# A change to a kernel

A Trainium2 kernel in raw Bass. Each change is traced through the code before it is run; then its result is given, and at the end why.

## The inputs

From the reference program:

~~~python
kernel_name = 'mk_prb_d1_jaxref_r8_29ecdc'
_drawn_inputs = setup_inputs
def setup_inputs(seed: int=0):
    np.random.seed(seed)
    _w = jnp.asarray
    def _L0_attn_setup():
        import jax, jax.numpy as jnp
        import numpy as np
        B, T, C, H = (2, 256, 128, 16)
        D = C // H
        def _alibi_slopes(n_heads):
            return 2.0 ** (-(8.0 / n_heads) * jnp.arange(1, n_heads + 1, dtype=jnp.float32))
        key = jax.random.key(seed)
        k1, k2, k3 = jax.random.split(key, 3)
        return {'x': jax.random.normal(k1, (B, T, C), dtype=jnp.float32), 'w_attn': jax.random.normal(k2, (C, 3 * C), dtype=jnp.float32) * 0.02, 'b_attn': jnp.zeros((3 * C,), dtype=jnp.float32), 'w_proj': jax.random.normal(k3, (C, C), dtype=jnp.float32) * 0.02, 'b_proj': jnp.zeros((C,), dtype=jnp.float32)}
    _L0_attn_in = _L0_attn_setup()
    def _L0_ffn_setup():
        import jax, jax.numpy as jnp
        import numpy as np
        E, H, I = (8, 128, 512)
        B, S = (4, 256)
        key = jax.random.key(seed)
        k0, k1, k2, k3 = jax.random.split(key, 4)
        s = 0.02
        return {'hidden_states': jax.random.normal(k0, (B, S, H), dtype=jnp.float32), 'w1': jax.random.normal(k1, (E, H, I), dtype=jnp.float32) * s, 'b1': jnp.zeros((E, I), dtype=jnp.float32), 'w2': jax.random.normal(k2, (E, I, H), dtype=jnp.float32) * s, 'b2': jnp.zeros((E, H), dtype=jnp.float32), 'wr': jax.random.normal(k3, (H, E), dtype=jnp.float32) * s, 'br': jnp.zeros((E,), dtype=jnp.float32)}
    _L0_ffn_in = _L0_ffn_setup()
    _d = {'L0_attn_x': _L0_attn_in['x'], 'L0_attn_w_attn': _L0_attn_in['w_attn'], 'L0_attn_b_attn': _L0_attn_in['b_attn'], 'L0_attn_w_proj': _L0_attn_in['w_proj'], 'L0_attn_b_proj': _L0_attn_in['b_proj'], 'L0_ffn_w1': _L0_ffn_in['w1'], 'L0_ffn_b1': _L0_ffn_in['b1'], 'L0_ffn_w2': _L0_ffn_in['w2'], 'L0_ffn_b2': _L0_ffn_in['b2'], 'L0_ffn_wr': _L0_ffn_in['wr'], 'L0_ffn_br': _L0_ffn_in['br']}
    _x0 = _d['L0_attn_x']
    _d['L0_attn_x'] = jax.random.normal(jax.random.fold_in(jax.random.key(seed), 1), (8, 512, 128), dtype=_x0.dtype)
    del _x0
    return _d
def setup_inputs(seed=0):
    import zlib
    import numpy as np
    out = dict(_drawn_inputs(seed))
    spreads = {'L0_attn_b_attn': (0.0, 0.382),
     'L0_attn_b_proj': (0.0, 0.1),
     'L0_ffn_b1': (0.0, 0.631),
     'L0_ffn_b2': (0.0, 0.1),
     'L0_ffn_br': (0.0, 0.1)}
    factors = {'L0_attn_w_attn': 3.866}
    for name, (base, spread) in spreads.items():
        noise = np.random.default_rng([zlib.crc32(name.encode()), seed]).standard_normal(out[name].shape)
        drawn = base * np.exp(spread * noise) if base else spread * noise
        out[name] = jnp.asarray(drawn.astype(out[name].dtype))
    for name, factor in factors.items():
        out[name] = (out[name] * factor).astype(out[name].dtype)
    return out
~~~

## The kernel

This version passes the check below. Parts that the changes do not touch are left out, as marked.

~~~python
from contextlib import ExitStack
import concourse.bass as bass
from concourse import mybir
F32 = mybir.dt.float32
BF16 = mybir.dt.bfloat16
U16 = mybir.dt.uint16
U32 = mybir.dt.uint32
I32 = mybir.dt.int32
ALU = mybir.AluOpType
ACT = mybir.ActivationFunctionType
AX_X = mybir.AxisListType.X
P = 128
NB = 8
T = 512
C = 128
H = 16
D = C // H
TB = T // P
NT = NB * TB
E = 8
I = 512
IC = I // P
# ... lines 23 to 37 left out
HALF = 64
SLOTS = H // 2
G = 4
NG = H // G
GROUPS = NB * NG
VW = D + 1
# ... lines 44 to 48 left out
FIRST = {0: 0, 4: 1, 8: 2, 10: 3}
LAST = {3: 0, 7: 1, 9: 2, 11: 3}
# ... lines 51 to 60 stand in the diff
    return FFN_AT + 2 * b
def proj_at(b):
# ... lines 63 to 67 left out
def block_kernel(nc, x, w_attn, b_attn, w_proj, b_proj, w1, b1, w2, b2, wr, br,
                 c_ident, c_bf, c_stack_q, c_stack_k, out):
    with ExitStack() as ctx:
        def sb(name, shape, dt=F32):
            return ctx.enter_context(nc.sbuf_tensor(name, shape, dt))
        def sem(name):
            return ctx.enter_context(nc.semaphore(name))
# ... lines 75 to 77 left out
        xt = sb("xt", [P, NT, C])
        xn = sb("xn", [P, NT, C])
        xnT = sb("xnT", [P, NT * P])
# ... lines 81 to 101 left out
        wpj = sb("wpj", [P, C])
        wrt = sb("wrt", [P, E])
        brow = sb("brow", [1, 2 * C])
        brow2 = sb("brow2", [1, 2, C])
        bqk_s = sb("bqk_s", [P, 2])
        bvc = sb("bvc", [P, 1])
        bvr = sb("bvr", [P, P])
        bpb = sb("bpb", [P, C])
        brb = sb("brb", [P, E])
        b1r = sb("b1r", [E * IC, P])
# ... lines 112 to 119 left out
        rstd = sb("rstd", [P, NT])
        nmr = sb("nmr", [P, NT])
        eps = sb("eps", [P, 1])
        warm = sb("warm", [P, 1])
        tmp = wcur[:].rearrange("p r w -> p (r w)")
        lg, lg2, eqw, oh = (tmp[:, n * NT * E:(n + 1) * NT * E].rearrange("p (n e) -> p n e", e=E) for n in range(4))
# ... lines 126 to 137 left out
        ones_f = sb("ones_f", [P, E * NT])
# ... lines 139 to 146 left out
        slotf = sb("slotf", [P, NT])
        slot = sb("slot", [P, NT], U32)
# ... lines 149 to 151 left out
        ps = ctx.enter_context(nc.psum_tensor("ps", [P, 8, T], F32))
        S_BANK = (0, 2)
        ST_BANK = (4, 5)
# ... lines 155 to 161 stand in the diff
        wqkv_loaded, wrt_loaded = sem("wqkv_loaded"), sem("wrt_loaded")
        rows_loaded = [sem(f"rows_loaded{p}") for p in range(2)]
        w1_loaded = sem("w1_loaded")
        eps_made = sem("eps_made")
        nmr_done = sem("nmr_done")
        xn_act_done = sem("xn_act_done")
        logits_read = sem("logits_read")
        counts_read = sem("counts_read")
        pv_zeroed = sem("pv_zeroed")
        zero_made = sem("zero_made")
        zero_stored = sem("zero_stored")
        consts_made = sem("consts_made")
        masks_made = sem("masks_made")
        vt_made = sem("vt_made")
        iotas_made = sem("iotas_made")
# ... lines 177 to 181 left out
        xn_last_done = sem("xn_last_done")
        xnT_ps = sem("xnT_ps")
        xnT_done = sem("xnT_done")
        b1_ps = sem("b1_ps")
        b1_done = sem("b1_done")
        logits_ps = sem("logits_ps")
# ... lines 188 to 195 left out
        brow_loaded = sem("brow_loaded")
# ... lines 197 to 200 left out
        bv_ps = sem("bv_ps")
        bias_made = sem("bias_made")
# ... lines 203 to 213 left out
        qk_ps = sem("qk_ps")
        qk_copied = sem("qk_copied")
        qk_left = sem("qk_left")
# ... lines 217 to 227 left out
        guard_copied = sem("guard_copied")
# ... lines 229 to 246 left out
        N_SMALL, N_ROWS = 5, 4
# ... lines 248 to 267 left out
        def _(sp):
            def load_x(b):
                sp.dma_start(xt[:, TB * b:TB * (b + 1), :],
# ... lines 271 to 273 left out
            def load_rows(par):
                for e in range(2):
                    at = HALF * e
                    sp.dma_start(stack[at + N_PROD:at + N_SCORE, par, 0].bitcast(U16), cq[:, e]
                                 ).then_inc(rows_loaded[par], 16)
                    sp.dma_start(stack[at + N_PROD:at + N_STACK, par, 1].bitcast(U16),
                                 ck[0:N_STACK - N_PROD, e]).then_inc(rows_loaded[par], 16)
            for b in range(NB // 2):
                load_x(b)
# ... lines 283 to 293 stand in the diff
                    if b >= 2:
                        for q in range(2):
                            sp.wait_ge(stack_loaded[b % 2][q], 16 * LOADS * (b // 2))
                elif j == 1:
                    sp.wait_ge(qk_middle[s], b + 1)
                else:
                    sp.wait_ge(qk_split[s], b + 1)
                rows = [r for r, part in enumerate((PARTS_Q, PARTS_K)[s]) if part == j]
                step = rows[1] - rows[0] if len(rows) > 1 else 1
                sp.dma_start(parts_dram[b % 2, s, rows[0]:rows[-1] + 1:step].rearrange("r d e s t -> (d e s) r t"),
                             qkp[:, s, j, :].unsqueeze(1).broadcast_to([P, len(rows), T])
# ... lines 305 to 308 left out
            def load_stack(b, q):
                if b >= 2:
                    sp.wait_ge(st_ps, NC_ * (NG * (b - 2) + 2 * q + 2))
                for s in range(2):
                    sp.wait_ge(parts_stored[s], 16 * STORES * (b + 1))
                half = SLOTS // 2
                for s in range(2):
                    for e in range(2):
                        at = HALF * e
                        sp.dma_start(stack[at:at + N_PROD, b % 2, s, half * q:half * (q + 1)],
                                     parts_dram[b % 2, s, :, :, e, half * q:half * (q + 1)]
                                     .rearrange("r d s t -> (r d) s t")).then_inc(stack_loaded[b % 2][q], 16)
            def load_guard(n):
                sp.wait_ge(guard_copied, n + 1)
                par, g = (n // NG) % 2, n % NG
                for j in range(N_GUARD):
                    for e in range(2):
                        row = 2 * TB * (2 * j + e)
                        at = HALF * e + N_SCORE + j
                        sp.dma_start(stack[at:at + 1, par, 0, 2 * g:2 * g + 2, :],
                                     guard_p[row:row + 2 * TB, n % 2, :]).then_inc(guard_loaded[n % 2], 16)
            for j in range(3):
                for s in range(2):
# ... lines 332 to 346 stand in the diff
                             w2[e].rearrange("(i p) c -> p i c", p=P)).then_inc(w1_loaded, 16)
                sp.dma_start(wall[:, e, B2_AT:B2_AT + C], b2[e].partition_broadcast(P)).then_inc(w1_loaded, 16)
            def load_tile(q, r):
                if not first(q):
                    sp.wait_ge(xsT_ps, FR * (q - 1) + r + 1)
                sp.dma_start(xst[:, r, :], xs_dram[bass.ds((FR * q + r) * P, P), :]).then_inc(xs_loaded[r], 16)
            def experts():
                sp.wait_ge(scattered, 16 * NT)
# ... lines 355 to 361 stand in the diff
                if (g, c) == (0, 8) and b + 2 < NB:
                    store_parts(b + 2, 0)
                if (g, c) == (2, 2) and b + 2 < NB:
                    store_parts(b + 2, 1)
                if (g, c) == (2, 4) and b + 2 < NB:
                    load_stack(b + 2, 0)
                if (g, c) == (0, 1) and 0 < b and b + 1 < NB:
                    load_stack(b + 1, 1)
                for d in range(NB):
                    if (n, c) == ((add_at(d), 8) if proj_first(d) else (proj_at(d), 11)):
                        sp.wait_ge(ys_added, d + 1)
                        sp.wait_ge(proj_added, d + 1)
                        sp.dma_start(out[d].rearrange("(n p) c -> p n c", p=P),
                                     xt[:, TB * d:TB * (d + 1), :]).then_inc(out_stored[d % 2], 16)
            timeline(experts, io_at)
            for r in range(2):
# ... lines 378 to 386 stand in the diff
                act.wait_ge(qk_ps, 2 * b + s + 1)
                if b:
                    act.wait_ge(parts_stored[s], 16 * STORES * b)
                act.activation(qkp[:, s, 0, :], ps[:, bank, :], ACT.Identity, bias=bqk_s[:, s:s + 1]
                               ).then_inc(qk_copied, 1)
            def guard_copy(n, bank=MISC):
                act.wait_ge(guard_ps, n + 1)
                if n >= 2:
                    act.wait_ge(guard_loaded[n % 2], 16 * 2 * N_GUARD * (n // 2))
                act.copy(guard_p[0:4 * TB * N_GUARD, n % 2, :], ps[0:4 * TB * N_GUARD, bank, 0:P]).then_inc(guard_copied, 1)
            def deviation(b):
                act.wait_ge(stats_done, b + 1)
# ... lines 399 to 433 stand in the diff
                         ident_b[:, HALF * (1 - k):HALF * (2 - k)]).then_inc(masks_made, 1)
# ... lines 435 to 452 stand in the diff
            def tile_act(q, r):
                n = FR * q + r
# ... lines 455 to 457 left out
                act.copy(xsT[:, r, :], ps[:, r, 0:P]).then_inc(xsT_done, 1)
            def tile_gelu(q, r):
# ... lines 460 to 463 left out
                for i in range(IC):
                    act.activation(hid[:, r, i, :], ps[:, 3 + r, i * P:(i + 1) * P], ACT.Gelu,
                                   bias=wcur[:, r, B1_AT + i:B1_AT + i + 1]).then_inc(hid_done, 1)
# ... lines 467 to 474 left out
            def act_at(n, c):
                b, g = divmod(n, NG)
                if n < GROUPS:
# ... lines 478 to 482 left out
                    act.wait_ge(st_ps, NC_ * n + c + 1)
                    p = probs[:, P_AT[sb_]:P_AT[sb_] + G * w].rearrange("p (s e w) -> p e s w", s=2, e=2)
# ... lines 485 to 493 stand in the diff
                    y = n // 2 - 1
                    act.wait_ge(pv_done, TB * (2 * y + 2))
                    if y >= 2:
                        act.wait_ge(yT_back, y - 1)
                    act.copy(yTs[:, y % 2, :], ps[:, PV_BANK, :]).then_inc(yT_copied, 1)
                if (g, c) == (0, 5) and b + 2 < NB:
                    copy_qk(b + 2, 0)
                if (g, c) == (1, 9) and b + 2 < NB:
                    copy_qk(b + 2, 1)
                if (g, c) == (1, 5) and b:
# ... lines 504 to 506 left out
                    act.copy(yn2[:], ps[:, MISC, :]).then_inc(y2_copied, 1)
            timeline(experts, act_at)
        @block.vector
        def _(dve):
# ... lines 511 to 515 left out
            dve.memset(eps[:], EPS).then_inc(eps_made, 1)
            dve.memset(bef[:, 0:1], 0.0)
            dve.memset(ones_f[:], 1.0).then_inc(consts_made, 1)
            def statistics(b):
                dve.wait_ge(x_loaded[b], 16)
                for t in range(TB * b, TB * (b + 1)):
                    last = dve.bn_stats(bst[:, t, :], xt[:, t, :])
                then(last)
                for t in range(TB * b, TB * (b + 1)):
                    last = dve.bn_aggr(mv[:, t, :], bst[:, t, :])
                last.then_inc(stats_done, 1)
            def normalise(b):
                own = slice(TB * b, TB * (b + 1))
                dve.wait_ge(std_done, b + 1)
                dve.reciprocal(rstd[:, own], std[:, own]).then_inc(rstd_done, 1)
# ... lines 531 to 537 stand in the diff
            def split_qk(b, s, bank=MISC):
# ... lines 539 to 541 left out
                dve.scalar_tensor_tensor(qkr[:, s, :], ps[:, bank, :], bqk_s[:, s:s + 1], qkp[:, s, 0, :],
# ... lines 543 to 556 stand in the diff
            def route_onehot():
# ... lines 558 to 560 left out
            def route_second():
                then(dve.scalar_tensor_tensor(lg2, oh, -BIG, lg, ALU.mult, ALU.add))
                then(dve.tensor_reduce(mx2[:], lg2, AX_X, ALU.max))
                dve.tensor_tensor(dgap[:], mx2[:], mx1[:], ALU.subtract).then_inc(gap_done, 1)
            def route_counts():
                dve.wait_ge(count_ps, 1)
                counted = ps[:, MISC, :].rearrange("p (k n e) -> p k e n", k=2, e=E)
                then(dve.tensor_copy(cnt.rearrange("p (e n) -> p e n", e=E), counted[:, 1]))
                dve.tensor_copy(pre, counted[:, 0]).then_inc(counts_read, 1)
                dve.wait_ge(counts_read, 1)
            def route_sums():
# ... lines 572 to 575 left out
            def route_tiles():
# ... lines 577 to 581 left out
            def route_ranks():
# ... lines 583 to 585 left out
            def route_slots():
# ... lines 587 to 589 left out
            def route_experts():
# ... lines 591 to 595 left out
            def route_gate():
# ... lines 597 to 599 left out
            def copy_v(b, bank=MISC):
                dve.wait_ge(v_ps, b + 1)
                dst = vt[:, b % 2].rearrange("p n (y q m) w -> p (n y) q m w", q=2, m=G)
                src = ps[:, bank, :].rearrange("p (a q m d) -> p a q m d", q=2, m=G, d=D)
                for q in range(2):
                    last = dve.tensor_copy(dst[:, :, q, :, q * VW:q * VW + D], src[:, :, q])
                last.then_inc(v_done, 1)
            def row_max(n, u):
                tb, slots = UNITS[u]
                w = P * (tb + 1)
                k = len(slots)
                src = ps[:, S_BANK[u % 2]:S_BANK[u % 2] + 2, 0:k * w].rearrange("p e (s w) -> p e s w", s=k)
                if u == 0 and n >= 2:
                    dve.wait_ge(guard_parted, n - 1)
# ... lines 614 to 652 stand in the diff
                return dve.value_load(eidx[0:1, bass.ds(FR * q + r, 1)], min_val=0, max_val=E - 1)
# ... lines 654 to 656 left out
            def tile_y(q, r):
# ... lines 658 to 662 left out
                dve.tensor_tensor(yst[:, r, :], ps[:, r, P:P + C], wcur[:, r, B2_AT:B2_AT + C],
                                  ALU.add).then_inc(ye_done, 1)
# ... lines 665 to 675 left out
            def normal(y):
                src = ps[:, MISC, :].rearrange("p (n i r) -> p n i r", n=TB, i=G)[:, :, :, 0:V2].rearrange(
# ... lines 678 to 683 left out
                for q in range(2):
                    g = 2 * (y % 2) + q
                    last = dve.tensor_tensor(yn[:, :, G * D * g:G * D * (g + 1)]
                                             .rearrange("p n (i d) -> p n i d", i=G),
# ... lines 688 to 700 stand in the diff
                    split_qk(b + 2, 0)
                if (g, c) == (0, 10) and b:
                    normal(2 * b - 1)
                if (g, c) == (1, 7) and b:
# ... lines 705 to 708 left out
                    own = xt[:, TB * (b - 1):TB * b, :]
                    dve.tensor_tensor(own, ps[:, MISC, :].rearrange("p (n c) -> p n c", n=TB), own,
                                      ALU.add).then_inc(proj_added, 1)
                if (g, c) == (1, 10) and b + 2 < NB:
# ... lines 713 to 719 left out
        def _(pool):
# ... lines 721 to 723 left out
            pool.iota(jj[:], pattern=[[1, NST]], base=0, channel_multiplier=0,
                      allow_small_or_imprecise_dtypes=True).then_inc(iotas_made, 1)
# ... lines 726 to 729 left out
            pool.tensor_copy(wqk_dh[:, 1].rearrange("p (d e s) -> p d e s", e=2, s=SLOTS),
                             wqkv[:, C:2 * C].rearrange("p (s e d) -> p d e s", e=2, d=D)).then_inc(wqk_done, 1)
            def normalise(b):
                t = TB * b + TB - 1
                pool.wait_ge(rstd_done, b + 1)
                pool.tensor_scalar(xn[:, t, :], xt[:, t, :], mv[:, t, 0:1], rstd[:, t:t + 1],
                                   ALU.subtract, ALU.mult).then_inc(xn_last_done, 1)
            def split_rest(b, s):
                pool.wait_ge(qk_left, 2 * b + s + 1)
                pool.tensor_copy(qkp[:, s, 1, :], qkr[:, s, :]).then_inc(qk_middle[s], 1)
                pool.wait_ge(qk_middle[s], b + 1)
                pool.tensor_tensor(qkp[:, s, 2, :], qkr[:, s, :], qkp[:, s, 1, :], ALU.subtract
                                   ).then_inc(qk_split[s], 1)
            def part_guard(n):
                pool.wait_ge(mx_done, NU * (n + 1))
                if n >= 2:
                    pool.wait_ge(guard_ps, n - 1)
                own = mx[:, n % 2].rearrange("p e s t -> p (e s t)")
                pool.tensor_copy(guard_n[:, n % 2, 0, :], own).then_inc(guard_high, 1)
# ... lines 749 to 773 stand in the diff
                pool.dma_start(ys_dram[bass.ds((FR * q + r) * P, P), :], yst[:, r, :]).then_inc(ys_stored[r], 16)
            def experts():
                pool.wait_ge(scattered, 16 * NT)
                pool.wait_ge(gate_done, 1)
                sorted_tiles(pool, store_tile)
                for r in range(FR):
# ... lines 780 to 786 stand in the diff
                    w = T - P * sb_
# ... lines 788 to 791 left out
                if c in SCATTER_AT and SCATTER_FROM <= n < SCATTER_FROM + NT // TB:
                    t = TB * (n - SCATTER_FROM) + SCATTER_AT.index(c)
# ... lines 794 to 800 stand in the diff
                                            xn[:, t, :], None).then_inc(scattered, 16)
                if (g, c) == (0, 7) and b + 2 < NB:
                    split_rest(b + 2, 0)
                if (g, c) == (2, 0) and b + 2 < NB:
                    split_rest(b + 2, 1)
                if n % 3 == 1 and c == 6 and n < 3 * NB:
                    b = n // 3
                    if b == 0:
                        pool.wait_ge(bias_made, 1)
                    own = xt[:, TB * b:TB * (b + 1), :]
                    pool.tensor_tensor(own, own, bpb[:].unsqueeze(1).broadcast_to([P, TB, C]), ALU.add
                                       ).then_inc(biased, 1)
                for d in range(NB):
# ... lines 814 to 818 left out
                    if (n, c) == (fetch_from(d) + 2, 2):
                        own = ysg[:, d]
                        pool.wait_ge(gathered[d % 2], 16 * TB * (d // 2 + 1))
                        pool.tensor_tensor(own, own, gate[:, TB * d:TB * (d + 1)].unsqueeze(2).broadcast_to([P, TB, C]),
                                           ALU.mult).then_inc(gated, 1)
                    if (n, c) == (add_at(d), 4):
                        own = xt[:, TB * d:TB * (d + 1), :]
# ... lines 826 to 829 left out
                        pool.tensor_tensor(own, own, ysg[:, d], ALU.add).then_inc(ys_added, 1)
            timeline(experts, pool_at)
        @block.tensor
        def _(pe):
# ... lines 834 to 850 stand in the diff
                          start=True, stop=True).then_inc(qk_ps, 1)
            def project_v(b, bank=MISC):
                for t in range(TB):
                    last = pe.matmul(ps[:, bank, t * P:(t + 1) * P], xnT[:, b * T + t * P:b * T + (t + 1) * P],
                                     wqkv[:, 2 * C:3 * C], start=True, stop=True)
                last.then_inc(v_ps, 1)
            def score_unit(n, u):
                tb, slots = UNITS[u]
                w = P * (tb + 1)
                par, g = (n // NG) % 2, n % NG
                k = len(slots)
                if u == 0 and g % 2 == 0:
                    pe.wait_ge(stack_loaded[par][g // 2], 16 * LOADS * (n // NG // 2 + 1))
                    if n < 2 * NG:
                        pe.wait_ge(rows_loaded[par], 16 * N_ROWS)
                if NU * n + u >= 2:
                    pe.wait_ge(mx_done, NU * n + u - 1)
                bank = [ps[:, S_BANK[u % 2] + e, 0:k * w].rearrange("p (s w) -> p s w", s=k) for e in range(2)]
                for i, s in enumerate(slots):
                    for e in (1, 0):
                        at = HALF * e
                        pe.matmul(bank[e][:, i, :],
                                  stack[at:at + N_SCORE, par, 0, 2 * g + s, tb * P:(tb + 1) * P],
                                  stack[at:at + N_SCORE, par, 1, 2 * g + s, 0:w], start=(i == 0), stop=False,
                                  skip_group_check=True)
                for h in range(2):
                    for e in (1, 0):
                        own = slice(HALF * e, HALF * (e + 1))
                        last = pe.matmul(bank[e][:, :, w - P + HALF * h:w - P + HALF * (h + 1)],
                                         (ident_b if h == e else swap_b[:])[own], tri2[own, 0:k, :],
                                         start=False, stop=(h == 1), skip_group_check=True)
                last.then_inc(s_ps, 1)
            def guard_back(n, bank=MISC):
# ... lines 884 to 940 stand in the diff
            def tile_transpose(q, r):
# ... lines 942 to 945 left out
                pe.transpose(ps[:, r, 0:P], xst[:, r, :], ident[:]).then_inc(xsT_ps, 1)
            def tile_up(q, r):
# ... lines 948 to 952 left out
                for i in range(IC):
                    last = pe.matmul(ps[:, 3 + r, i * P:(i + 1) * P],
                                     wcur[:, r, W1_AT + i * P:W1_AT + (i + 1) * P], xsT[:, r, :],
                                     start=True, stop=True)
                last.then_inc(hid_ps, 1)
            def tile_down(q, r):
                for i in range(IC):
                    pe.wait_ge(hid_done, IC * (FR * q + r) + i + 1)
                    last = pe.matmul(ps[:, r, P:P + C], hid[:, r, i, :],
                                     wcur[:, r, W2_AT + i * C:W2_AT + (i + 1) * C],
                                     start=(i == 0), stop=(i == IC - 1))
                last.then_inc(ye_ps, 1)
# ... lines 965 to 970 left out
            def experts():
                pe.wait_ge(mx_done, NU * (FFN_AT + LEAD))
                pe.wait_ge(exp_done, NC_ * FFN_AT)
# ... lines 974 to 977 left out
            def weigh(n, sb_):
# ... lines 979 to 988 left out
                for m in range(G):
                    last = pe.matmul(ps[32 * m:32 * m + V2, PV_BANK, P * sb_:T],
# ... lines 991 to 994 left out
                last.then_inc(pv_done, 1)
            def y_back(y):
                pe.wait_ge(yT_copied, y + 1)
                for t in range(TB):
                    last = pe.transpose(ps[:, MISC, t * P:(t + 1) * P], yTs[:, y % 2, t * P:(t + 1) * P], ident[:])
                last.then_inc(yT_back, 1)
            def pe_at(n, c):
                b, g = divmod(n, NG)
                if n < GROUPS:
# ... lines 1004 to 1006 left out
                    if c == 0:
                        pe.wait_ge(guard_loaded[n % 2], 16 * 2 * N_GUARD * (n // 2 + 1))
                        if n == 0:
                            pe.wait_ge(xnT_done, NB)
                    if NC_ * n + c >= 2:
                        pe.wait_ge(exp_done, NC_ * n + c - 1)
                    for i, s in enumerate(slots):
                        last = pe.matmul(ps[:, ST_BANK[c % 2], i * w:(i + 1) * w],
# ... lines 1015 to 1021 stand in the diff
                if c == 3 and 0 < n <= GROUPS:
                    weigh(n - 1, 3)
                if c == 7 and n < GROUPS:
# ... lines 1025 to 1039 stand in the diff
                        pe.wait_ge(proj_added, b)
                    if g == 3:
# ... lines 1042 to 1049 stand in the diff
                    elif b < NB:
                        pe.wait_ge(guard_copied, n + 2)
# ... lines 1052 to 1054 left out
                if (g, c) == (1, 4) and b:
                    pe.wait_ge(y_norm, 2 * b)
                    pe.wait_ge(guard_copied, min(n + 2, GROUPS))
# ... lines 1058 to 1064 stand in the diff
                    for t in range(TB):
                        last = pe.matmul(ps[:, MISC, t * C:(t + 1) * C], yn2[:, t * P:(t + 1) * P], wpj[:],
                                         start=True, stop=True)
                    last.then_inc(proj_ps, 1)
                if (g, c) == (1, 8) and b + 2 < NB:
                    pe.wait_ge(guard_copied, n + 2)
# ... lines 1071 to 1080 stand in the diff
                    project_v(b + 1)
            timeline(experts, pe_at)
# ... lines 1083 to 1093 left out
    for _ in range(N_ALIBI):
# ... lines 1095 to 1099 left out
    before = top_bits(np.broadcast_to(np.where(in_block < block, -BIG, 0.0), (CM, H, T)).astype(np.float32))[0]
# ... lines 1101 to 1121 left out
~~~

## The check

Each version is built for the chip and then run in the instruction-level simulator with its race detector on. The run must end, and the outputs must be finite and agree with the reference within bounds. A version can fail by a data race, a semaphore race, a deadlock, NaN or inf, wrong values, a read of memory that it has not written, or a refusal by the build. The simulator fills memory that was never written with NaN and refuses most reads of bytes that still belong to an earlier tile. The race detector takes semaphore waits and drains, with what follows from them, as order. Queue order serves between TensorE's matmuls and transposes, except in the row-tile case below; on another engine it does not order a compute instruction's write after an earlier compute instruction's read, whatever the distance. It also counts as data races, when nothing orders them, two engines on one PSUM bank and 32-partition quadrant, reads included; two matmuls from different row tiles of one tiling mode into one bank and quadrant; and two Pool instructions in which different Q7 cores both read or both write the same 16 partitions, the cores being counted from each operand's start partition. A wait on an engine's compute instruction covers its earlier compute instructions. Most reads of SBUF or PSUM bytes last written under another tensor's name are refused, padding included.

## Change 1, to the kernel above

~~~diff
--- before.py
+++ after.py
@@ -51,10 +51,10 @@
 UNITS = [(3, (0,)), (3, (1,)), (2, (0,)), (2, (1,)), (1, (0, 1)), (0, (0, 1))]
 NU = len(UNITS)
 LEAD = 2
-FFN_AT = 11
+FFN_AT = 12
 P_AT = [G * sum(T - P * n for n in range(sb_)) for sb_ in range(TB)]
 P_COLS = P_AT[-1] + G * P
-SCATTER_FROM, SCATTER_AT = 3, (1, 4, 5, 8)
+SCATTER_FROM, SCATTER_AT = 4, (1, 4, 5, 8)
 LOADS, STORES = 4, 3
 FETCH_AT = (1, 5)
 def fetch_from(b):
@@ -155,7 +155,7 @@
         PV_BANK, MISC = 6, 7
         XT_BANK = (4, 5)
         QK_BANK = ((0, 1), (2, 3))
-        FRONT, LOGITS = PV_BANK, MISC
+        FRONT = PV_BANK
         x_loaded = [sem(f"x_loaded{b}") for b in range(NB)]
         small_loaded = sem("small_loaded")
         ident_loaded, cbf_loaded = sem("ident_loaded"), sem("cbf_loaded")
@@ -283,11 +283,6 @@
             load_rows(0)
             for b in range(NB // 2, NB):
                 load_x(b)
-            sp.dma_start(bvc[:], b_attn[2 * C:3 * C].rearrange("(c o) -> c o", o=1)).then_inc(small_loaded, 16)
-            sp.dma_start(bpb[:], b_proj.partition_broadcast(P)).then_inc(small_loaded, 16)
-            sp.dma_start(brb[:], br.partition_broadcast(P)).then_inc(small_loaded, 16)
-            sp.dma_start(b1r[:], b1.rearrange("e (i p) -> (e i) p", p=P)).then_inc(small_loaded, 16)
-            sp.dma_start(wpj[:], w_proj).then_inc(small_loaded, 16)
             def store_part(b, s, j):
                 if j == 0:
                     sp.wait_ge(qk_copied, 2 * b + s + 1)
@@ -332,15 +327,20 @@
                     store_part(0, s, j)
             for q in range(2):
                 load_stack(0, q)
+            sp.dma_start(bvc[:], b_attn[2 * C:3 * C].rearrange("(c o) -> c o", o=1)).then_inc(small_loaded, 16)
+            sp.dma_start(bpb[:], b_proj.partition_broadcast(P)).then_inc(small_loaded, 16)
+            sp.dma_start(brb[:], br.partition_broadcast(P)).then_inc(small_loaded, 16)
+            sp.dma_start(b1r[:], b1.rearrange("e (i p) -> (e i) p", p=P)).then_inc(small_loaded, 16)
+            sp.dma_start(wpj[:], w_proj).then_inc(small_loaded, 16)
             for s in range(2):
                 store_parts(1, s)
             sp.wait_ge(zero_made, 1)
             zeros = probs[:, 0:NST * C]
             sp.dma_start(xs_dram.rearrange("(p n) c -> p (n c)", p=P), zeros).then_inc(zero_stored, 16)
             load_rows(1)
+            load_guard(0)
             for q in range(2):
                 load_stack(1, q)
-            load_guard(0)
             def load_weights(e):
                 sp.dma_start(wall[:, e, W1_AT:W1_AT + I], w1[e]).then_inc(w1_loaded, 16)
                 sp.dma_start(wall[:, e, W2_AT:W2_AT + IC * C].rearrange("p (i c) -> p i c", i=IC),
@@ -355,7 +355,7 @@
                 sorted_tiles(sp, load_tile)
             def io_at(n, c):
                 b, g = divmod(n, NG)
-                if c == 3 and n + 1 < GROUPS:
+                if c == (10 if n == 0 else 3) and n + 1 < GROUPS:
                     load_guard(n + 1)
                 if c == 4 and n < E:
                     load_weights(n)
@@ -378,9 +378,9 @@
                 sp.wait_ge(out_stored[r], 16 * (NB // 2))
         @block.scalar
         def _(act):
+            act.dma_start(brow[:], b_attn[0:2 * C].rearrange("(o c) -> o c", o=1)).then_inc(brow_loaded, 16)
             act.dma_start(ident[:], c_ident).then_inc(ident_loaded, 16)
             act.dma_start(wqkv[:], w_attn).then_inc(wqkv_loaded, 16)
-            act.dma_start(brow[:], b_attn[0:2 * C].rearrange("(o c) -> o c", o=1)).then_inc(brow_loaded, 16)
             act.dma_start(wrt[:], wr).then_inc(wrt_loaded, 16)
             act.dma_start(cbf[:].bitcast(U16), c_bf).then_inc(cbf_loaded, 16)
             def copy_qk(b, s, bank=MISC):
@@ -399,35 +399,39 @@
                 act.activation(std[:, TB * b:TB * (b + 1)], mv[:, TB * b:TB * (b + 1), 1], ACT.Sqrt,
                                bias=eps[:]).then_inc(std_done, 1)
             def normalise(b):
-                t = TB * b + 2
                 act.wait_ge(nmr_done, b + 1)
-                act.activation(xn[:, t, :], xt[:, t, :], ACT.Identity, bias=nmr[:, t:t + 1], scale=rstd[:, t:t + 1]
-                               ).then_inc(xn_act_done, 1)
+                for t in range(TB * b + (1 if b else 2), TB * b + (3 if b else 4)):
+                    last = act.activation(xn[:, t, :], xt[:, t, :], ACT.Identity, bias=nmr[:, t:t + 1],
+                                          scale=rstd[:, t:t + 1])
+                last.then_inc(xn_act_done, 1)
             def copy_xnT(b):
                 act.wait_ge(xnT_ps, b + 1)
                 act.copy(xnT[:, b * T:(b + 1) * T], ps[:, XT_BANK[b % 2], :]).then_inc(xnT_done, 1)
             act.wait_ge(eps_made, 1)
             act.activation(warm[:], eps[:], ACT.Sqrt)
-            deviation(0)
-            normalise(0)
             act.wait_ge(brow_loaded, 16)
             act.mul(brow2[:, 0].rearrange("p (d e s) -> p d e s", e=2, s=SLOTS),
                     brow[:, 0:C].rearrange("p (s e d) -> p d e s", e=2, d=D), Q_SCALE).then_inc(brow_done, 1)
             act.copy(brow2[:, 1].rearrange("p (d e s) -> p d e s", e=2, s=SLOTS),
                      brow[:, C:2 * C].rearrange("p (s e d) -> p d e s", e=2, d=D)).then_inc(brow_done, 1)
-            copy_xnT(0)
-            deviation(1)
+            deviation(0)
+            normalise(0)
             act.wait_ge(bqk_ps, 1)
             act.copy(bqk_s[:], ps[:, FRONT, 0:2]).then_inc(bias_scaled, 1)
+            deviation(1)
             normalise(1)
+            copy_xnT(0)
+            deviation(2)
             act.wait_ge(bias_scaled, 1)
-            for s in range(2):
-                copy_qk(0, s, QK_BANK[0][s])
+            copy_qk(0, 0, QK_BANK[0][0])
+            normalise(2)
+            copy_qk(0, 1, QK_BANK[0][1])
             copy_xnT(1)
-            deviation(2)
             act.wait_ge(qk_left, 2)
             act.copy(qkp[:, 1, 1, :], qkr[:, 1, :]).then_inc(qk_middle[1], 1)
-            normalise(2)
+            deviation(3)
+            normalise(3)
+            copy_xnT(2)
             act.wait_ge(cbf_loaded, 16)
             for k in range(2):
                 act.copy(swap_b[:, HALF * k:HALF * (k + 1)],
@@ -435,18 +439,23 @@
                 for e in range(2):
                     own = slice(HALF * e, HALF * (e + 1))
                     act.copy(tri2[own, k, :], mask_b[own, own]).then_inc(masks_made, 1)
-            copy_xnT(2)
-            deviation(3)
-            normalise(3)
+            deviation(4)
+            normalise(4)
+            copy_xnT(3)
             for s in range(2):
                 copy_qk(1, s, QK_BANK[1][s])
-            copy_xnT(3)
-            for b in range(4, NB):
-                deviation(b)
-                normalise(b)
-                copy_xnT(b)
-                if b == 6:
-                    guard_copy(0, FRONT)
+            deviation(5)
+            copy_xnT(4)
+            normalise(5)
+            copy_xnT(5)
+            deviation(6)
+            deviation(7)
+            act.activation(warm[:], eps[:], ACT.Exp)
+            normalise(6)
+            guard_copy(0, FRONT)
+            copy_xnT(6)
+            normalise(7)
+            copy_xnT(7)
             act.wait_ge(b1_ps, 1)
             act.copy(wall[:, :, B1_AT:B1_AT + IC], ps[:, FRONT, 0:E * IC].rearrange("p (e i) -> p e i", e=E)
                      ).then_inc(b1_done, 1)
@@ -485,9 +494,9 @@
                     act.activation(p[:, e, slots[0]:slots[0] + ns],
                                    ps[:, ST_BANK[c % 2], 0:ns * w].rearrange("p (s w) -> p s w", s=ns),
                                    ACT.Exp).then_inc(exp_done, 1)
-                if c == 3 and n + 1 < GROUPS:
+                if c == (9 if n == 0 else 3) and n + 1 < GROUPS:
                     guard_copy(n + 1)
-                if (n, c) == (1, 0):
+                if (n, c) == (2, 11):
                     act.wait_ge(gap_done, 1)
                     act.activation(gexp[:], dgap[:], ACT.Exp).then_inc(gexp_done, 1)
                 if c == 4 and g % 2 == 0 and 0 < n <= GROUPS:
@@ -531,7 +540,7 @@
                 dve.wait_ge(rstd_done, b + 1)
                 dve.scalar_tensor_tensor(nmr[:, own], mv[:, own, 0], -1.0, rstd[:, own], ALU.mult, ALU.mult
                                          ).then_inc(nmr_done, 1)
-                for t in range(TB * b, TB * b + 2):
+                for t in range(TB * b, TB * b + (1 if b else 2)):
                     last = dve.tensor_scalar(xn[:, t, :], xt[:, t, :], mv[:, t, 0:1], rstd[:, t:t + 1],
                                              ALU.subtract, ALU.mult)
                 last.then_inc(xn_done, 1)
@@ -543,14 +552,17 @@
                                          ALU.add, ALU.subtract).then_inc(qk_left, 1)
             def over_e(ap):
                 return ap.unsqueeze(2).broadcast_to([P, NT, E])
-            def route_logits():
-                dve.wait_ge(logits_ps, NB)
-                dve.wait_ge(small_loaded, 16 * N_SMALL)
-                dve.wait_ge(iotas_made, 1)
-                dve.tensor_tensor(lg, ps[:, LOGITS, 0:NT * E].rearrange("p (n e) -> p n e", e=E),
-                                  brb[:].unsqueeze(1).broadcast_to([P, NT, E]), ALU.add).then_inc(logits_read, 1)
-                dve.wait_ge(logits_read, 1)
+            def route_logits(q):
+                half = NT // 2
+                dve.wait_ge(logits_ps, q + 1)
+                if q == 0:
+                    dve.wait_ge(small_loaded, 16 * N_SMALL)
+                    dve.wait_ge(iotas_made, 1)
+                dve.tensor_tensor(lg[:, half * q:half * (q + 1)],
+                                  ps[:, MISC, 0:half * E].rearrange("p (n e) -> p n e", e=E),
+                                  brb[:].unsqueeze(1).broadcast_to([P, half, E]), ALU.add).then_inc(logits_read, 1)
             def route_first():
+                dve.wait_ge(logits_read, 2)
                 then(dve.tensor_reduce(mx1[:], lg, AX_X, ALU.max))
                 then(dve.tensor_tensor(eqw, lg, over_e(mx1[:]), ALU.is_equal))
                 then(dve.tensor_tensor(eqw, eqw, w8[:].unsqueeze(1).broadcast_to([P, NT, E]), ALU.mult))
@@ -614,39 +626,30 @@
                 dve.wait_ge(s_ps, NU * n + u + 1)
                 dve.tensor_reduce(mx[:, n % 2, :, slots[0]:slots[0] + k, tb], src, AX_X, ALU.max, negate=True
                                   ).then_inc(mx_done, 1)
-            statistics(0)
-            normalise(0)
-            statistics(1)
-            normalise(1)
+            for b in range(3):
+                statistics(b)
+                normalise(b)
             split_qk(0, 0, QK_BANK[0][0])
             split_qk(0, 1, QK_BANK[0][1])
-            statistics(2)
-            normalise(2)
+            statistics(3)
+            normalise(3)
             dve.wait_ge(qk_middle[1], 1)
             dve.tensor_tensor(qkp[:, 1, 2, :], qkr[:, 1, :], qkp[:, 1, 1, :], ALU.subtract).then_inc(qk_split[1], 1)
-            statistics(3)
-            normalise(3)
+            statistics(4)
+            normalise(4)
             for s in range(2):
                 split_qk(1, s, QK_BANK[1][s])
-            statistics(4)
-            normalise(4)
-            dve.wait_ge(vt_made, 3)
-            copy_v(0, FRONT)
-            for u in range(2):
-                row_max(0, u)
             statistics(5)
             normalise(5)
-            for u in range(2, NU):
+            for u in range(NU):
                 row_max(0, u)
-            dve.wait_ge(bv_ps, 1)
-            dve.tensor_tensor(bpb[:], bpb[:], ps[:, FRONT, 0:C], ALU.add).then_inc(bias_made, 1)
             for b in range(6, NB):
                 statistics(b)
                 normalise(b)
-            for u in range(NU):
-                row_max(1, u)
-                if u == 3:
-                    route_logits()
+            dve.wait_ge(vt_made, 3)
+            copy_v(0, FRONT)
+            dve.wait_ge(bv_ps, 1)
+            dve.tensor_tensor(bpb[:], bpb[:], ps[:, FRONT, 0:C], ALU.add).then_inc(bias_made, 1)
             dve.wait_ge(b1_done, 1)
             dve.memset(ps[:, PV_BANK, :], 0.0).then_inc(pv_zeroed, 1)
             def expert_of(q, r):
@@ -688,13 +691,17 @@
                                              src[:, :, :, q, 0:D],
                                              rcp[:, :, :, q].unsqueeze(3).broadcast_to([P, TB, G, D]), ALU.mult)
                 last.then_inc(y_norm, 1)
-            routing = {(0, 1): route_first, (0, 3): route_onehot, (0, 9): route_second, (1, 5): route_counts,
-                       (1, 7): route_sums, (1, 9): route_tiles, (2, 1): route_ranks, (2, 3): route_slots,
-                       (2, 7): route_experts, (2, 9): route_gate}
+            routing = {(1, 7): route_first, (1, 9): route_onehot, (2, 5): route_second, (2, 7): route_counts,
+                       (2, 9): route_sums, (2, 11): route_tiles, (3, 1): route_ranks, (3, 3): route_slots,
+                       (3, 7): route_experts, (3, 9): route_gate}
             def dve_at(n, c):
                 b, g = divmod(n, NG)
-                if c % 2 == 0 and n + LEAD < GROUPS:
+                if n == 0:
+                    row_max(1 + c // NU, c % NU)
+                elif c % 2 == 0 and n + LEAD < GROUPS:
                     row_max(n + LEAD, c // 2)
+                if (n, c) in ((0, 11), (1, 5)):
+                    route_logits(n)
                 if (n, c) in routing:
                     routing[n, c]()
                 if (g, c) == (0, 6) and b + 2 < NB:
@@ -749,25 +756,24 @@
                 pool.wait_ge(guard_high, n + 1)
                 pool.tensor_tensor(guard_n[:, n % 2, 1, :], own, guard_n[:, n % 2, 0, :], ALU.subtract
                                    ).then_inc(guard_parted, 1)
-            normalise(0)
-            normalise(1)
+            for b in range(1, 3):
+                normalise(b)
             split_rest(0, 0)
-            normalise(2)
+            for b in range(3, 5):
+                normalise(b)
+            split_rest(1, 0)
+            normalise(5)
+            split_rest(1, 1)
+            part_guard(0)
+            for b in range(6, NB):
+                normalise(b)
             pool.memset(vt[:], 0.0).then_inc(vt_made, 1)
             pool.wait_ge(vt_made, 1)
             v_of = vt[:].rearrange("p a n (y q m) w -> p (a n y) q m w", q=2, m=G)
             for q in range(2):
                 pool.memset(v_of[:, :, q, :, q * VW + D], 1.0).then_inc(vt_made, 1)
-            normalise(3)
-            split_rest(1, 0)
-            normalise(4)
-            split_rest(1, 1)
             pool.wait_ge(small_loaded, 16 * N_SMALL)
             pool.tensor_copy(bvr[:], bvc[:].broadcast_to([P, P])).then_inc(bv_spread, 1)
-            normalise(5)
-            part_guard(0)
-            normalise(6)
-            normalise(7)
             def store_tile(q, r):
                 pool.wait_ge(ye_done, FR * q + r + 1)
                 pool.sem_inc(pool_passed, 1)
@@ -780,7 +786,7 @@
                     pool.wait_ge(ys_stored[r], 16 * (NST // FR))
             def pool_at(n, c):
                 b, g = divmod(n, NG)
-                if c == 0 and n + 1 < GROUPS:
+                if c == (8 if n == 0 else 0) and n + 1 < GROUPS:
                     part_guard(n + 1)
                 if c in LAST and n < GROUPS:
                     sb_ = LAST[c]
@@ -794,7 +800,7 @@
                     if t == 0:
                         pool.wait_ge(xn_done, NB)
                         pool.wait_ge(xn_act_done, NB)
-                        pool.wait_ge(xn_last_done, NB)
+                        pool.wait_ge(xn_last_done, NB - 1)
                         pool.wait_ge(slots_done, 1)
                         pool.wait_ge(zero_stored, 16)
                     pool.indirect_dma_start(xs_dram, bass.IndirectOffsetOnAxis(ap=slot[:, t:t + 1], axis=0),
@@ -834,17 +840,18 @@
             def transposes(b):
                 pe.wait_ge(xn_done, b + 1)
                 pe.wait_ge(xn_act_done, b + 1)
-                pe.wait_ge(xn_last_done, b + 1)
+                if b:
+                    pe.wait_ge(xn_last_done, b)
                 if b >= 2:
                     pe.wait_ge(xnT_done, b - 1)
                 for t in range(TB):
                     last = pe.transpose(ps[:, XT_BANK[b % 2], t * P:(t + 1) * P], xn[:, TB * b + t, :], ident[:])
                 last.then_inc(xnT_ps, 1)
-            def logits(b):
-                pe.wait_ge(xnT_done, b + 1)
-                for t in range(TB * b, TB * (b + 1)):
-                    last = pe.matmul(ps[:, LOGITS, t * E:(t + 1) * E], xnT[:, t * P:(t + 1) * P], wrt[:],
-                                     start=True, stop=True)
+            def logits(q):
+                half = NT // 2
+                for t in range(half):
+                    last = pe.matmul(ps[:, MISC, t * E:(t + 1) * E], xnT[:, (half * q + t) * P:(half * q + t + 1) * P],
+                                     wrt[:], start=True, stop=True)
                 last.then_inc(logits_ps, 1)
             def project_qk(b, s, bank=MISC):
                 pe.matmul(ps[:, bank, :], wqk_dh[:, s, :], xnT[:, b * T:(b + 1) * T],
@@ -884,57 +891,46 @@
                 pe.wait_ge(guard_parted, n + 1)
                 pe.matmul(ps[0:4 * TB * N_GUARD, bank, 0:P], guard_n[:, n % 2].rearrange("p j c -> p (j c)"), ident_b,
                           start=True, stop=True).then_inc(guard_ps, 1)
-            pe.wait_ge(ident_loaded, 16)
-            transposes(0)
+            pe.wait_ge(consts_made, 1)
+            for _ in range(5):
+                pe.matmul(ps[:, QK_BANK[0][0], 0:E * NT], ones_f[:, 0:P], ones_f[:], start=True, stop=True)
             pe.wait_ge(brow_done, 2)
-            pe.wait_ge(consts_made, 1)
             for s in range(2):
                 last = pe.matmul(ps[:, FRONT, s:s + 1], brow2[:, s, :], ones_f[0:1, 0:1], start=True, stop=True)
             last.then_inc(bqk_ps, 1)
+            pe.wait_ge(ident_loaded, 16)
+            transposes(0)
             pe.wait_ge(wqk_done, 2)
             pe.wait_ge(xnT_done, 1)
             for s in range(2):
                 project_qk(0, s, QK_BANK[0][s])
             transposes(1)
-            pe.wait_ge(wrt_loaded, 16)
-            logits(0)
             transposes(2)
-            logits(1)
+            pe.wait_ge(xnT_done, 2)
             for s in range(2):
                 project_qk(1, s, QK_BANK[1][s])
             transposes(3)
-            logits(2)
+            transposes(4)
             pe.wait_ge(bias_scaled, 1)
             project_v(0, FRONT)
-            transposes(4)
-            logits(3)
+            transposes(5)
             pe.wait_ge(masks_made, 6)
             pe.wait_ge(qk_left, 4)
-            score_unit(0, 0)
-            score_unit(0, 1)
-            transposes(5)
-            score_unit(0, 2)
-            logits(4)
-            for u in range(3, NU):
+            for u in range(NU):
                 score_unit(0, u)
             pe.wait_ge(v_done, 1)
+            guard_back(0, FRONT)
+            for b in range(6, NB):
+                transposes(b)
             pe.wait_ge(bv_spread, 1)
+            pe.wait_ge(guard_copied, 1)
             pe.matmul(ps[:, FRONT, 0:C], bvr[:], wpj[:], start=True, stop=True).then_inc(bv_ps, 1)
-            transposes(6)
-            logits(5)
             pe.wait_ge(bias_made, 1)
-            guard_back(0, FRONT)
-            transposes(7)
-            logits(6)
-            logits(7)
-            pe.wait_ge(guard_copied, 1)
             pe.wait_ge(small_loaded, 16 * N_SMALL)
             pe.transpose(ps[:, FRONT, 0:E * IC], b1r[:], ident[0:E * IC, 0:E * IC]).then_inc(b1_ps, 1)
-            for u in range(NU):
-                score_unit(1, u)
             def count_experts():
                 pe.wait_ge(onehot_done, 1)
-                pe.wait_ge(guard_copied, 3)
+                pe.wait_ge(guard_copied, 4)
                 oh2 = ohb[:].rearrange("p n e -> p (n e)")
                 pe.matmul(ps[:, MISC, 0:NT * E], tri_b, oh2, start=True, stop=True)
                 pe.matmul(ps[:, MISC, NT * E:2 * NT * E], ones_b, oh2, start=True, stop=True).then_inc(count_ps, 1)
@@ -1015,7 +1011,9 @@
                                          stack[at:at + N_STACK, b % 2, 1, 2 * g + s, P * sb_:P * (sb_ + 1)],
                                          stack[at:at + N_STACK, b % 2, 0, 2 * g + s, P * sb_:T], start=True, stop=True)
                     last.then_inc(st_ps, 1)
-                if c % 2 == 0 and n + LEAD < GROUPS:
+                if n == 0:
+                    score_unit(1 + c // NU, c % NU)
+                elif c % 2 == 0 and n + LEAD < GROUPS:
                     score_unit(n + LEAD, c // 2)
                 if c == 1 and 0 < n <= GROUPS:
                     weigh(n - 1, 2)
@@ -1025,15 +1023,15 @@
                     weigh(n, 0)
                 if c == 11 and n < GROUPS:
                     weigh(n, 1)
-                if c == 2 and n + 1 < GROUPS:
+                if c == (9 if n == 0 else 2) and n + 1 < GROUPS:
                     if n == 0:
-                        pe.wait_ge(logits_read, 1)
+                        pe.wait_ge(qk_left, 2 * 2 + 1)
                     elif g == 0:
                         pe.wait_ge(v_done, b + 1)
                     if g == 1 and b:
                         pe.wait_ge(y_norm, 2 * b)
                     elif g == 1:
-                        pe.wait_ge(qk_left, 2 * (b + 2) + 1)
+                        pe.wait_ge(logits_read, 1)
                     if g == 2 and b + 2 < NB:
                         pe.wait_ge(qk_left, 2 * (b + 2) + 2)
                     elif g == 2:
@@ -1042,8 +1040,14 @@
                         pe.wait_ge(y_norm, 2 * b + 1)
                     guard_back(n + 1)
                 if (g, c) == (0, 4) and b + 2 < NB:
+                    if b:
+                        pe.wait_ge(guard_copied, n + 2)
+                    project_qk(b + 2, 0)
+                if (n, c) in ((0, 10), (1, 4)):
                     pe.wait_ge(guard_copied, n + 2)
-                    project_qk(b + 2, 0)
+                    if n == 0:
+                        pe.wait_ge(wrt_loaded, 16)
+                    logits(n)
                 if (g, c) == (0, 9) and b:
                     if b + 2 < NB:
                         pe.wait_ge(qk_left, 2 * (b + 2) + 1)
@@ -1058,7 +1062,7 @@
                     for t in range(TB):
                         last = pe.transpose(ps[:, MISC, t * P:(t + 1) * P], yn[:, t, :], ident[:])
                     last.then_inc(y2_ps, 1)
-                if (n, c) == (1, 4):
+                if (n, c) == (2, 4):
                     count_experts()
                 if (g, c) == (1, 6) and b:
                     pe.wait_ge(y2_copied, b)
@@ -1071,10 +1075,12 @@
                     if b:
                         pe.wait_ge(proj_added, b)
                     else:
-                        pe.wait_ge(counts_read, 1)
+                        pe.wait_ge(logits_read, 2)
                     project_qk(b + 2, 1)
                 if (g, c) == (2, 8) and n < GROUPS:
                     pe.wait_ge(guard_copied, n + 2)
+                    if n == 2:
+                        pe.wait_ge(counts_read, 1)
                     y_back(2 * b)
                 if (g, c) == (3, 5) and b + 1 < NB:
                     pe.wait_ge(guard_copied, n + 2)
~~~

### Trace

1. Hunks in order.
- Constants: `FFN_AT` 11→12, `SCATTER_FROM` 3→4. `LOGITS` goes, so logits use MISC (bank 7).
- SP: the five small loads follow `load_stack(0, q)`. `load_guard(0)` precedes `load_stack(1, q)`. `load_guard(1)` moves to (0,10).
- ACT: `brow` load first, two `xn` tiles per block, new prologue order, a second `warm` write, `guard_copy(1)` at (0,9), `gexp` at (2,11).
- DVE: two tiles in block 0, else one. `route_logits` in halves, new prologue, `row_max` for groups 1 and 2 in group 0, routing later.
- Pool: `normalise` for b=1..7 only, `vt` memsets later, `part_guard(1)` at (0,8), wait `NB - 1`.
- PE: conditional `xn_last_done`, five warm matmuls in bank 0, logits in halves, new prologue, score units of groups 1 and 2 in group 0, `count_experts` at (2,4), new MISC waits.

2. Are all `xn` tiles written once? b=0: DVE 0,1; ACT `range(2, 4)`. b=3: DVE 12; ACT 13,14; Pool 15. b=7: DVE 28; ACT 29,30; Pool 31. `xn_act_done` rises once per block, on the last of the pair. Pool gives 7 increments; `pe.wait_ge(xn_last_done, b)` asks 1..7, and the scatter asks 7. Counts agree.

3. The warm matmuls read `ones_f[:, 0:P]` and `ones_f[:]`, 256 columns, after `consts_made` 1. Output is 1 KiB in bank 0. `project_qk(0, 0)` overwrites it on TensorE, in queue order; nobody reads the ones. The new `act.activation(warm[:], eps[:], ACT.Exp)` rewrites `warm`: ACT has waited on its own `bias_scaled` since the first write, which orders the pair.

4. Does the prologue lock? ACT does brow2; PE does bqk, then transposes(0) after deviation(0)/normalise(0). ACT deviation(1), normalise(1) need DVE block 1 only. copy_xnT(0) gives `xnT_done` 1, so PE projects qk 0 and transposes 1 and 2. DVE has finished block 2 (deviation(2) precedes copy_qk(0,0)) and splits. ACT's `qk_left` 2 wait is met, then it gives `qk_middle[1]`. DVE statistics(3) feeds deviation(3); Pool gives blocks 1,2, split_rest(0,0), then 3,4. PE waits `xnT_done` 2 (copy_xnT(1)), projects qk 1, transposes 3 (needs `xnT_done` 2) and 4 (needs 3, from copy_xnT(2)).
 ACT `copy_qk(1, s)` needs `parts_stored` 48 each: SP stores parts 0 from ACT, Pool and DVE results already issued ahead. No cycle.

5. Middle: PE transposes(5) needs `xnT_done` 4 and `xn_act_done` 6, both ahead of ACT's copy_xnT(5). Score units 0..5 need `masks_made` 2+4=6 and `qk_left` 4; banks 0-3 are then free, since the split follows ACT's copy. DVE takes the six maxima, then statistics(6). ACT has deviation(6), deviation(7) ready, so DVE's normalise(6) and (7) do not wait on PE.
 PE waits `v_done` 1: copy_v(0) follows DVE normalise(7) and `vt_made` 3; Pool reaches the memsets after normalise(7), which needs `rstd_done` 8 only. Could ACT be stuck at `guard_copy(0, FRONT)` while DVE needs it? Both deviations stand before it, so no.
 PE guard_back(0), transposes(6) (ACT normalise(6) is before the guard copy), transposes(7) after ACT normalise(7) and `xnT_done` 6. It closes.

6. Bank 6 users: bqk, read by ACT (`bias_scaled`); v, read by DVE (`v_done`); guard, read by ACT (`guard_copied` 1 waited); bv, read by DVE (`bias_made`); b1, read by ACT (`b1_done`); DVE memset. Every handover has its wait. The `bv` matmul reads `wpj`: `bv_spread` follows Pool's wait for 80 on `small_loaded`, and SP issues those loads ahead of store_parts(1), with no dependence on PE's late part.

7. Pool adds bias into `xt` at n=1 while ACT read more tiles than before. `bias_made` follows `bv_ps`, which follows transposes(7), which waited `xn_act_done` 8, `xn_done` 8 and `xn_last_done` 7. All readers of `xt`, Pool's own included, are ordered before the write.

8. Group 0 maxima: c=0..5 gives group 1, c=6..11 group 2; n=1 starts group 3. At c=0, PE waits `mx_done` 5; at c=11 (n=2,u=5) 16. Group 2 rewrites `mx[:, 0]`; row_max(2,0) waits `guard_parted` 1, from part_guard(0). Group 3 waits 2, from part_guard(1) at (0,8), which needs `mx_done` 12, met at c=5. PE's group 2 unit 0 waits `stack_loaded[0][1]` 64. n=12 then expects `mx_done` 6*14=84, exactly groups 0..13.

9. MISC in group 0: (0,4) `project_qk(2, 0)`, nothing earlier uses bank 7 in the printed prologue; ACT copy at c=5, DVE split at c=6. (0,9): PE waits `qk_left` 5 and `guard_parted` 2, guard_back(1); ACT copies at c=9 after exp 9, which PE issued before the guard. (0,10): `guard_copied` 2, `wrt_loaded`, logits(0) in columns 0:128, with `xnT_done` 8 waited at c=0. DVE reads at (0,11).
 (1,2): `logits_read` 1, guard_back(2). (1,4): `guard_copied` 3, logits(1) on tiles 16..31. DVE reads at (1,5). (1,8): `logits_read` 2, project_qk(2,1). (2,2): `qk_left` 6. (2,4): `guard_copied` 4, counts. (2,8): `counts_read` 1, y_back(0); DVE reads the counts at (2,7). (3,2): `y_norm` 1. Each handover is closed.

10. SP in group 0: at (0,8) store_parts(2,0) needs Pool's split at (0,7); then load_guard(1) at (0,10) needs `guard_copied` 2. PE needs that guard at (1,0). No cycle: neither Pool (0,7) nor ACT (0,9) needs SP past (0,8).

11. Routing: `route_first` waits `logits_read` 2, both halves. onehot (1,9) precedes counts on PE (2,4). gap at (2,5) precedes ACT's (2,11); gate at (3,9). Slots at (3,3) precede the scatter at (4,1). Scatter covers n=4..11, 8*4=32 tiles, before experts at 12.

12. `FFN_AT` 12: `fetch_from` 12..26, gating up to n=28, within 32 groups. `add_at`, `proj_first` and the waits in 826-829 and 705-708 are left out. Could the add of one block now fall in the same group as its projection? The printed SP line chooses by `proj_first(d)` and waits both `ys_added` and `proj_added`, so either order is foreseen; the printed lines show no fault.

13. The `qkr` reuse wait in `split_qk` (539-541) is also left out; the order of DVE's split of block 1 after the block 0 reads is kept. No fault found. The riskiest new access is logits(0) and (1) in bank 7 between guards; `pe.wait_ge(logits_read, 1)`, `pe.wait_ge(logits_read, 2)` and the `guard_copied` waits close it. The forecast is a pass.

Verdict before the run: it passes the check (chance of passing: 84 in 100).

### Result

The version passed the check. It also gave the right result on a Trainium2 chip.

## Why change 1 passed

A near version failed with a data race:

~~~text
RaceCondition: Single-core race (core 0)
WRITE(xnT) without proper synchronization with prior op READ(xnT) which is PE instruction #23, but this WRITE is only synchronized with PE instructions through #17.
Prior Instruction I-3734 :  PE Matmult out=[dt.float32@ps_set+1536:[[4096, 128], [1, 512]]] in=[dt.float32@xnT_set+512:[[4096, 128], [1, 512]], dt.float32@wqk_dh_set+128:[[256, 128], [1, 128]]] start_tensor_calc=True stop_tensor_calc=True tile_size=(128, 128) tile_position=(0, 0)  update:S[qk_ps]++1
Current Instruction I-607 : ACT TensorCopy wait:S[xnT_ps]>=2 out=[dt.float32@xnT_set+512:[[4096, 128], [1, 512]]] in=[dt.float32@ps_set+2560:[[4096, 128], [1, 512]]]  update:S[xnT_done]++1
~~~

From that version to this one:

~~~diff
--- before.py
+++ after.py
@@ -167,5 +167,4 @@
         xn_act_done = sem("xn_act_done")
         logits_read = sem("logits_read")
-        kept_on = sem("kept_on")
         counts_read = sem("counts_read")
         pv_zeroed = sem("pv_zeroed")
@@ -908,4 +907,5 @@
             transposes(1)
             transposes(2)
+            pe.wait_ge(xnT_done, 2)
             for s in range(2):
                 project_qk(1, s, QK_BANK[1][s])
~~~

The easiest place to break was the projection of block 1. The old prologue ran `logits(1)` before `project_qk(1, s, ...)`, and the old `logits` opened with `pe.wait_ge(xnT_done, b + 1)`, so TensorE had waited for 2. The change takes the logits out of the prologue and drops that wait. What precedes the projection is now `transposes(2)`, whose `pe.wait_ge(xnT_done, b - 1)` asks only 1, which is block 0.

The added `pe.wait_ge(xnT_done, 2)` closes this: ACT's `copy_xnT(1)` must finish before TensorE reads those columns.

The near version differs there by that wait. Its message pairs I-3734, a Matmult that reads `xnT_set+512` with `wqk_dh_set+128` (block 1, s = 1) and raises `qk_ps`, with I-607, ACT's copy into the same 512 columns, held only by `xnT_ps` at 2. The write was ordered with PE instructions through #17, while the read is #23. The projection could therefore run before its input was written.

The rule comes from the message and the check: a cross-engine read and write of the same bytes need a semaphore between them. The halved `logits(q)` needs no wait of its own, since `pe.wait_ge(xnT_done, NB)` stands at n = 0, c = 0.

The trace in hindsight. The deciding fact is in step 4: "PE waits `xnT_done` 2 (copy_xnT(1)), projects qk 1". It was used there to test for a lock, not for order; step 1 does not list the wait removed from `logits`, and step 13 names the bank 7 handovers as the riskiest access. The reasons therefore cover the real risk only in passing. Steps 12 and 13 left `add_at`, `proj_first` and the `qkr` reuse wait open, as left-out lines; the result settles that they caused no failure in this check.

To carry over. When a block that carries a wait is moved out of a prologue, check each later reader on that engine, here the projection after `logits(1)`, for the semaphore value which the moved block had supplied.
